# A change to a kernel

A Trainium2 kernel in raw Bass. Each change is traced through the code before it is run; then its result is given, and at the end why.

## The inputs

From the reference program:

~~~python
kernel_name = 'mk_conv_seq_d2_conv_nchw384_r4_236d52'
~~~

The reference program's inputs, by name, type and shape:

~~~text
x: float32 [32, 96, 16, 16]
L0_conv_qkv_w: float32 [96, 288]
L0_conv_qkv_b: float32 [288]
L0_conv_proj_w: float32 [96, 96]
L0_conv_proj_b: float32 [96]
L0_conv_rel_bias: float32 [225, 12]
L0_conv_norm1_g: float32 [96]
L0_conv_norm1_b: float32 [96]
L0_conv_norm2_g: float32 [96]
L0_conv_norm2_b: float32 [96]
L0_conv_fc1_w: float32 [96, 384]
L0_conv_fc1_b: float32 [384]
L0_conv_fc2_w: float32 [384, 96]
L0_conv_fc2_b: float32 [96]
L1_conv_ln_g: float32 [96, 16, 16]
L1_conv_ln_b: float32 [96, 16, 16]
L1_conv_wq_p: float32 [8, 12, 12]
L1_conv_bq_p: float32 [8, 12]
L1_conv_wq_d: float32 [96, 1, 3, 3]
L1_conv_bq_d: float32 [96]
L1_conv_wk_p: float32 [8, 12, 12]
L1_conv_bk_p: float32 [8, 12]
L1_conv_wk_d: float32 [96, 1, 3, 3]
L1_conv_bk_d: float32 [96]
L1_conv_wv_p: float32 [8, 12, 12]
L1_conv_bv_p: float32 [8, 12]
L1_conv_wv_d: float32 [96, 1, 3, 3]
L1_conv_bv_d: float32 [96]
L1_conv_alpha: float32 [8]
L1_conv_w_f: float32 [96, 96]
L1_conv_b_f: float32 [96]
~~~

## The kernel

This version passes the check below. Parts that the changes do not touch are left out, as marked.

~~~python
from contextlib import ExitStack
import numpy as np
import concourse.bass as bass
from concourse import mybir
ALU = mybir.AluOpType
ACT = mybir.ActivationFunctionType
AX_X = mybir.AxisListType.X
F32 = mybir.dt.float32
B, C, H, W = 32, 96, 16, 16
N = H * W
HEADS, HD = 12, 8
WS, SS = 8, 4
WN = WS * WS
GROUP = 4
NG = HEADS // GROUP
PAIRS = 2
HP = HEADS // 2
SC = HEADS * WN
VC = HD + 1
HID = 4 * C
HT = HID // 128
REL = 2 * WS - 1
NH2, HC = 8, 12
SET_HEADS = 3
SET = SET_HEADS * HC
SETS = -(-NH2 // SET_HEADS)
EPS = 1e-5
SCALE = HD ** -0.5
PADW = W + 2
SIDE = 3
TAPS = SIDE * SIDE
STACK = SIDE * SET + SIDE + 1
ROWS = H * PADW
CHUNK = 2 * N
BLOCKED = -1e30
def need(engine, semaphore, count):
# ... lines 37 to 46 stand in the diff
    if between:
        between()
    with engine.Fori(1, B // 2 - tail) as i:
        step(i * 2, i, 0)
        step(i * 2 + 1, i, 1)
    for half in range(B // 2 - tail, B // 2):
        step(half * 2, half, 0)
        step(half * 2 + 1, half, 1)
def real(t):
    return not isinstance(t, int) or 0 <= t < B
def past(t):
    return isinstance(t, int) and t >= B
def is_image(t, other):
    return isinstance(t, int) and t == other
def build(nc, a, debug=None):
    ctx = ExitStack()
    with ctx:
        def sb(name, shape, dt=F32):
            return ctx.enter_context(nc.sbuf_tensor(name, shape, dt))
        def sem(name):
            return ctx.enter_context(nc.semaphore(name))
        stream = sb("stream", [C, B * N])
        ident = sb("ident", [128, 128])
        center = sb("center", [C, C])
        average = sb("average", [C, C])
        w = {name: sb(name, shape) for name, shape in (
            ("fc1", [C, HID]), ("fc2", [128, HT, C]), ("fc1_b", [128, HT]), ("fc2_b", [C, 1]),
            ("norm2_g", [C, 1]), ("norm2_b", [C, 1]),
            ("ln_g", [C, N]), ("ln_b", [C, N]),
            ("point", [3 * SET, SETS, SET]), ("point_b", [3 * SET, SETS]),
            ("taps", [3 * SET, SETS, TAPS]), ("taps_b", [3 * SET, SETS]),
            ("final", [C, C]), ("final_b", [C, 1]), ("alpha", [C, 1]),
            ("block_mask", [C, C]))}
        weights_in = sem("weights_in")
        zeroed_points = sem("zeroed_points")
        with ExitStack() as p1:
            window_attention(nc, p1, a, sem, stream, ident, center, average, w, weights_in, zeroed_points)
# ... lines 84 to 86 left out
        mixed = sb("mixed", [C, B * N])
        stats = sb("stats", [C, B, 6])
# ... lines 89 to 95 left out
def dump(nc, sem, stream, out):
    done = sem("dumped")
    with nc.Block() as block:
        @block.sync
        def _(sp):
            for t in range(B):
                sp.dma_start(out[t].rearrange("c h w -> c (h w)"), stream[:, t * N:(t + 1) * N]).then_inc(done, 16)
            sp.wait_ge(done, 16 * B)
# ... lines 104 to 116 left out
        (w["ln_g"][:, :], a["L1_conv_ln_g"].rearrange("c h w -> c (h w)")),
        (w["ln_b"][:, :], a["L1_conv_ln_b"].rearrange("c h w -> c (h w)")),
        (w["final"][:, :], a["L1_conv_w_f"]),
        (w["final_b"][:, :], column("L1_conv_b_f")),
        (w["block_mask"][:, :], a["c_block_mask"]),
    ]
    loads += [(w["fc1_b"][:, k:k + 1], column("L0_conv_fc1_b", k, 128)) for k in range(HT)]
    for k, n in enumerate("qkv"):
        for j in range(SET_HEADS):
            at = slice(j * HC, (j + 1) * HC)
            heads = a[f"L1_conv_w{n}_p"][j::SET_HEADS]
            loads.append((w["point"][k * SET + j * HC:k * SET + (j + 1) * HC, 0:heads.shape[0], at],
                          heads.rearrange("s o c -> o s c")))
        for name, flat in (("point_b", a[f"L1_conv_b{n}_p"].rearrange("h (c a) -> (h c) a", a=1)),
                           ("taps", a[f"L1_conv_w{n}_d"].rearrange("c a i j -> c (a i j)")),
                           ("taps_b", a[f"L1_conv_b{n}_d"].rearrange("(c a) -> c a", a=1))):
            for g in range(SETS):
                count = min(SET, C - g * SET)
                loads.append((w[name][k * SET:k * SET + count, g] if name == "taps" else
                              w[name][k * SET:k * SET + count, g:g + 1], flat[g * SET:g * SET + count]))
    loads += [(w["alpha"][h * HC:(h + 1) * HC, :],
               a["L1_conv_alpha"][h:h + 1].rearrange("(b a) -> b a", a=1).to_broadcast((HC, 1))) for h in range(NH2)]
    return loads
def window_attention(nc, ctx, a, sem, stream, ident, center, average, w_late, weights_in, zeroed_points):
    def sb(name, shape, dt=F32):
        return ctx.enter_context(nc.sbuf_tensor(name, shape, dt))
    def bank(name, count=1):
        return ctx.enter_context(nc.psum_tensor(name, [128, count, 512], F32))
    head_mask = sb("head_mask", [C, GROUP])
    shift_mask = sb("shift_mask", [128, PAIRS, WN])
    rel_rows = sb("rel_rows", [128, WN, HEADS])
    bias = sb("bias", [128, PAIRS, SC])
    w_in = sb("w_in", [C, 3 * C])
    w_qkv = sb("w_qkv", [C, 3 * C])
    w_proj = sb("w_proj", [C, C])
    cols = sb("cols", [C, 7])
    b_q = sb("b_q", [C, 1])
    b_k = sb("b_k", [C, 1])
    b_v = sb("b_v", [C, 1])
    b_kj = sb("b_kj", [C, GROUP])
    b_proj = sb("b_proj", [C, 1])
    x_in = sb("x_in", [C, 2, N])
    squares = sb("squares", [C, N])
    log_var = sb("log_var", [C, N])
    eps = sb("eps", [C, 1])
    rstd = sb("rstd", [C, N])
    normed = sb("normed", [C, 2 * PAIRS, 2, WN])
    q_sb = sb("q_sb", [C, N])
    k_blocks = sb("k_blocks", [C, GROUP, N])
    v_blocks = sb("v_blocks", [128, 2, PAIRS, HP + 2, 2, 2, VC])
    scores = sb("scores", [128, PAIRS, SC])
    peak = sb("peak", [128, PAIRS, HEADS])
    probs_t = sb("probs_t", [128, SC])
    recip = sb("recip", [128, HEADS])
    heads_out = sb("heads_out", [128, C])
    out_t = sb("out_t", [C, 2, N])
    ps_scores = bank("ps_scores", NG)
    ps_probs = bank("ps_probs", 2)
    ps_out = bank("ps_out")
# ... lines 176 to 184 stand in the diff
    ps_ot = ps_out[0:C, 0, 384:512]
    consts_in = sem("consts_in")
    rel_in = sem("rel_in")
    set_up = sem("set_up")
    pe_set = sem("pe_set")
    zeroed = sem("zeroed")
# ... lines 191 to 197 stand in the diff
    block = ctx.enter_context(nc.Block())
    @block.sync
    def _(sp):
        for dst, src in (
            (ident[:, :], a["c_ident"]), (center[:, :], a["c_center"]), (average[:, :], a["c_average"]),
            (head_mask[:, :], a["c_head_mask"]), (shift_mask[:, :, :], a["c_shift_mask"]),
            (w_in[:, :], a["L0_conv_qkv_w"]), (w_proj[:, :], a["L0_conv_proj_w"]),
            (cols[:, 0:1], a["L0_conv_norm1_g"].rearrange("(c a) -> c a", a=1)),
            (cols[:, 1:2], a["L0_conv_norm1_b"].rearrange("(c a) -> c a", a=1)),
            *((cols[:, 2 + k:3 + k], a["L0_conv_qkv_b"][k * C:(k + 1) * C].rearrange("(c a) -> c a", a=1))
              for k in range(3)),
            (cols[:, 5:6], a["L0_conv_proj_b"].rearrange("(c a) -> c a", a=1)),
        ):
            sp.dma_start(dst, src).then_inc(consts_in, 16)
        late = weight_loads(a, w_late)
        def step(t, half, par):
            need(sp, s["rolled"], (t - 1) * 3)
            xt = x[bass.ds(t, 1)] if not isinstance(t, int) else x[t:t + 1]
            xt = xt.rearrange("a c h w -> c (a h w)")
            sp.dma_start(x_in[:, par, 0:N - SS * W], xt[:, SS * W:N]).then_inc(x_landed[par], 16)
            sp.dma_start(x_in[:, par, N - SS * W:N], xt[:, 0:SS * W]).then_inc(x_landed[par], 16)
        def load_late_weights():
            sp.wait_ge(zeroed_points, 4)
# ... lines 221 to 226 stand in the diff
        nc.gpsimd.memset(w_late["point"][:, :, :], 0.0).then_inc(zeroed_points, 1)
        nc.gpsimd.memset(w_late["taps"][:, :, :], 0.0).then_inc(zeroed_points, 1)
        nc.gpsimd.memset(w_late["point_b"][:, :], 0.0).then_inc(zeroed_points, 1)
        nc.gpsimd.memset(w_late["taps_b"][:, :], 0.0).then_inc(zeroed_points, 1)
        nc.gpsimd.memset(v_blocks[:, :, :, :, :, :, :], 0.0).then_inc(zeroed, 1)
        nc.gpsimd.memset(eps[:, :], EPS).then_inc(zeroed, 1)
        pool.wait_ge(zeroed, 2)
        for e in range(2):
            for par in range(2):
                nc.gpsimd.memset(v_blocks[64 * e:64 * e + 64, par, :, :, :, e, HD:VC], 1.0).then_inc(zeroed, 1)
        def subtract_peak(t, p):
            u = t * 2 + p
            pool.wait_ge(s["peak_ready"], u + 1)
            sc = scores[:, p, :].rearrange("p (h m) -> p h m", m=WN)
            nc.gpsimd.tensor_tensor(sc, sc, peak[:, p, :].unsqueeze(2).to_broadcast((128, HEADS, WN)),
                                    ALU.subtract).then_inc(s["shifted"], 1)
        def step(t, half, par):
            subtract_peak(t, 0)
            subtract_peak(t, 1)
        image_loop(pool, step)
    @block.scalar
    def _(act):
        table = a["L0_conv_rel_bias"]
        for half in range(2):
            for y in range(WS):
                runs = bass.AP(table.tensor, y * REL * HEADS, [[HEADS, WS], [REL * HEADS, WS], [1, WS * HEADS]])
                at = half * WN + y * WS
                act.dma_start(rel_rows[at:at + WS, :, :].rearrange("p (r c) h -> p r (c h)", r=WS),
                              runs).then_inc(rel_in, 16)
        def square(t):
            act.wait_ge(s["centred_ready"], t + 1)
            need(act, s["var_ready"], t)
            nc.scalar.activation(squares[:, :], centred, ACT.Square).then_inc(s["squares_ready"], 1)
        def inverse_deviation(t):
            act.wait_ge(s["var_ready"], t + 1)
            need(act, s["rstd_ready"], t)
            nc.scalar.activation(log_var[:, :], ps_var, ACT.Ln, bias=eps[:, 0:1]).then_inc(s["log_ready"], 1)
# ... lines 264 to 276 stand in the diff
        def copy_turned(t, p):
# ... lines 278 to 284 stand in the diff
            nc.scalar.copy(out_t[:, par, p * 2 * WN:(p + 1) * 2 * WN], ps_ot).then_inc(s["ot_copied"], 1)
        nc.scalar.preload_act_table_set("natural_log_exp_and_others")
        act.wait_ge(zeroed, 6)
        act.wait_ge(set_up, 7)
# ... lines 289 to 307 stand in the diff
    @block.vector
    def _(dve):
        def fold(k):
            dve.wait_ge(set_up, k)
        dve.wait_ge(consts_in, 16 * 13)
        nc.vector.tensor_scalar(w_qkv[:, :], w_in[:, :], cols[:, 0:1], None, ALU.mult).then_inc(set_up, 1)
        dve.wait_ge(pe_set, 3)
        nc.vector.tensor_tensor(b_q[:, :], ps_a[0:C, 0, 0:1], cols[:, 2:3], ALU.add).then_inc(set_up, 1)
        nc.vector.tensor_tensor(b_k[:, :], ps_a[0:C, 0, 1:2], cols[:, 3:4], ALU.add).then_inc(set_up, 1)
        nc.vector.tensor_tensor(b_v[:, :], ps_a[0:C, 0, 2:3], cols[:, 4:5], ALU.add).then_inc(set_up, 1)
        fold(3)
        nc.vector.tensor_scalar(b_q[:, :], b_q[:, :], SCALE, None, ALU.mult).then_inc(set_up, 1)
        nc.vector.tensor_scalar(b_kj[:, :], head_mask[:, :], b_k[:, 0:1], None, ALU.mult).then_inc(set_up, 1)
        dve.wait_ge(pe_set, 4)
        nc.vector.tensor_tensor(b_proj[:, :], ps_b[0:C, 0, 0:1], cols[:, 5:6], ALU.add).then_inc(set_up, 1)
        dve.wait_ge(rel_in, 16 * 2 * WS)
        for p in range(PAIRS):
            nc.vector.tensor_tensor(bias[:, p, :].rearrange("p (h m) -> p h m", m=WN),
                                    rel_rows[:, ::-1, :].rearrange("p m h -> p h m"),
                                    shift_mask[:, p, :].unsqueeze(1).to_broadcast((128, HEADS, WN)),
                                    ALU.add).then_inc(set_up, 1)
        dve.wait_ge(zeroed, 6)
        def roll(t, half, par):
            dve.wait_ge(x_landed[par], (half + 1) * 32)
            src = grid(x_in[:, par, :])
            dst = windows(stream[:, bass.ds(t * N, N)])
            for w, c0, n, at in ((0, 0, WS, SS), (1, 0, SS, WS + SS), (1, SS, SS, 0)):
                nc.vector.tensor_copy(dst[:, :, w, :, c0:c0 + n],
                                      src[:, :, at:at + n].rearrange("p (a r) c -> p a r c", a=2)).then_inc(s["rolled"], 1)
        def normalise(t):
            dve.wait_ge(s["rstd_ready"], t + 1)
            need(dve, s["v_ready"], t)
            def twice(ap):
                return ap.rearrange("p (w m) -> p w m", m=WN).unsqueeze(2).to_broadcast((C, 2 * PAIRS, 2, WN))
# ... lines 342 to 361 stand in the diff
            need(dve, s["turned"], u - 1)
            nc.vector.tensor_tensor(scores[:, p, :].rearrange("p (g c) -> p g c", g=NG),
                                    ps_scores[:, :, 0:GROUP * WN],
                                    bias[:, p, :].rearrange("p (g c) -> p g c", g=NG), ALU.add).then_inc(s["biased"], 1)
            dve.wait_ge(s["biased"], u + 1)
            need(dve, s["shifted"], u - 1)
            nc.vector.tensor_reduce(peak[:, p, :], scores[:, p, :].rearrange("p (h m) -> p h m", m=WN),
                                    AX_X, ALU.max).then_inc(s["peak_ready"], 1)
        def weigh_heads(t, p):
            u = t * 2 + p
            dve.wait_ge(s["pv_ready"], u + 1)
            need(dve, s["heads_ready"], u * 2)
            for w in range(2):
                rows = slice(64 * w, 64 * w + 64)
                nc.vector.reciprocal(recip[rows, :].rearrange("p (q e) -> p q e", e=2),
                                     ps_pv[rows, :, w, :, HD]).then_inc(s["recip_ready"], 1)
            dve.wait_ge(s["recip_ready"], (u + 1) * 2)
            need(dve, s["ot_ready"], u)
            for w in range(2):
                rows = slice(64 * w, 64 * w + 64)
                r = recip[rows, :].rearrange("p (q e) -> p q e", e=2).unsqueeze(3).to_broadcast((64, HP, 2, HD))
                nc.vector.tensor_tensor(heads_out[rows, :].rearrange("p (q e d) -> p q e d", q=HP, e=2),
                                        ps_pv[rows, :, w, :, 0:HD], r, ALU.mult).then_inc(s["heads_ready"], 1)
        def add_residual(t):
            dve.wait_ge(s["proj_ready"], t + 1)
            dst = stream[:, bass.ds(t * N, N)]
# ... lines 388 to 412 stand in the diff
        pe.wait_ge(consts_in, 16 * 13)
        for k in range(3):
            nc.tensor.matmul(ps_a[0:C, 0, k:k + 1], w_in[:, k * C:(k + 1) * C], cols[:, 1:2],
                             start=True, stop=True, skip_group_check=True).then_inc(pe_set, 1)
        pe.wait_ge(set_up, 4)
        nc.tensor.matmul(ps_b[0:C, 0, 0:1], w_proj[:, :], b_v[:, 0:1], start=True, stop=True).then_inc(pe_set, 1)
# ... lines 419 to 440 stand in the diff
                                      skip_group_check=True)
            mm.then_inc(s["v_ready"], 1)
# ... lines 443 to 450 stand in the diff
                for w in range(2):
                    tokens = slice((2 * p + w) * WN, (2 * p + w + 1) * WN)
                    q, k = q_sb[ch, tokens], k_blocks[ch, :, tokens]
                    mm = nc.tensor.matmul(ps_scores[64 * w:64 * w + 64, g, 0:GROUP * WN], q, k, start=True, stop=True)
            mm.then_inc(s["scores_ready"], 1)
        def turn(t, p):
            u = t * 2 + p
# ... lines 458 to 464 stand in the diff
            u = t * 2 + p
            pe.wait_ge(s["turned_copied"], u + 1)
            pe.wait_ge(s["v_copied"], (t + 1) * 4)
            need(pe, s["ot_copied"], u)
            for q in range(HP):
                mm = nc.tensor.matmul(ps_out[:, 0, q * 4 * VC:(q + 3) * 4 * VC], probs_t[:, q * 128:(q + 1) * 128],
                                      v_blocks[:, par, p, q:q + 3, :, :, :].rearrange("p q w e c -> p (q w e c)"),
                                      start=True, stop=True, skip_group_check=True)
            mm.then_inc(s["pv_ready"], 1)
        def turn_heads(t, p):
            u = t * 2 + p
            pe.wait_ge(s["heads_ready"], (u + 1) * 2)
            nc.tensor.transpose(ps_ot, heads_out[:, :], ident[:, :]).then_inc(s["ot_ready"], 1)
        def project(t, par, vs):
            pe.wait_ge(s["ot_copied"], (t + 1) * 2)
            pe.wait_ge(s["v_copied"], vs * 4)
            nc.tensor.matmul(ps_proj, w_proj[:, :], out_t[:, par, :], start=True, stop=True).then_inc(s["proj_ready"], 1)
# ... lines 482 to 508 stand in the diff
def chunk_loop(engine, step):
    n = B * N // CHUNK
    step(0, 0, 0)
    step(1, 0, 1)
    with engine.Fori(1, n // 2 - 1) as i:
        step(i * 2, i, 0)
        step(i * 2 + 1, i, 1)
    step(n - 2, n // 2 - 1, 0)
    step(n - 1, n // 2 - 1, 1)
def mlp(nc, ctx, sem, stream, mixed, stats, center, average, w):
    CHUNKS = B * N // CHUNK
    def sb(name, shape, dt=F32):
        return ctx.enter_context(nc.sbuf_tensor(name, shape, dt))
    with ExitStack() as norm:
        ps_centred = norm.enter_context(nc.psum_tensor("ps_centred", [128, 2, CHUNK], F32))
        ps_var = norm.enter_context(nc.psum_tensor("ps_var2", [128, 2, CHUNK], F32))
        squares, log_var, rstd = (norm.enter_context(nc.sbuf_tensor(n, [C, 2, CHUNK], F32))
                                  for n in ("squares2", "log_var2", "rstd2"))
        eps = norm.enter_context(nc.sbuf_tensor("eps2", [C, 1], F32))
        eps_set = sem("eps_set")
        s = {n: sem(n + "_2") for n in ("centred_ready", "squares_ready", "var_ready", "log_ready",
                                        "rstd_ready", "normed_ready")}
        with nc.Block() as block:
            @block.gpsimd
            def _(pool):
                nc.gpsimd.memset(eps[:, :], EPS).then_inc(eps_set, 1)
            @block.tensor
            def _(pe):
                def centre(k, par):
                    need(pe, s["normed_ready"], k - 1)
                    nc.tensor.matmul(ps_centred[0:C, par, :], center[:, :], stream[:, bass.ds(k * CHUNK, CHUNK)],
                                     start=True, stop=True).then_inc(s["centred_ready"], 1)
                def spread(k, par):
                    pe.wait_ge(s["squares_ready"], k + 1)
                    need(pe, s["log_ready"], k - 1)
                    nc.tensor.matmul(ps_var[0:C, par, :], average[:, :], squares[:, par, :],
                                     start=True, stop=True).then_inc(s["var_ready"], 1)
                def step(k, half, par):
                    if not is_image(k, CHUNKS - 1):
                        centre(k + 1, 1 - par)
                    spread(k, par)
                centre(0, 0)
                chunk_loop(pe, step)
            @block.scalar
            def _(act):
                act.wait_ge(eps_set, 1)
                def square(k, par):
                    act.wait_ge(s["centred_ready"], k + 1)
                    need(act, s["var_ready"], k - 1)
                    nc.scalar.activation(squares[:, par, :], ps_centred[0:C, par, :],
                                         ACT.Square).then_inc(s["squares_ready"], 1)
                def step(k, half, par):
                    if not is_image(k, CHUNKS - 1):
                        square(k + 1, 1 - par)
                    act.wait_ge(s["var_ready"], k + 1)
                    need(act, s["rstd_ready"], k - 1)
                    nc.scalar.activation(log_var[:, par, :], ps_var[0:C, par, :], ACT.Ln,
                                         bias=eps[:, 0:1]).then_inc(s["log_ready"], 1)
                    act.wait_ge(s["log_ready"], k + 1)
                    need(act, s["normed_ready"], k - 1)
                    nc.scalar.activation(rstd[:, par, :], log_var[:, par, :], ACT.Exp,
                                         scale=-0.5).then_inc(s["rstd_ready"], 1)
                nc.scalar.preload_act_table_set("natural_log_exp_and_others")
                square(0, 0)
                chunk_loop(act, step)
            @block.vector
            def _(dve):
                def step(k, half, par):
                    dve.wait_ge(s["rstd_ready"], k + 1)
                    nc.vector.tensor_tensor(mixed[:, bass.ds(k * CHUNK, CHUNK)], ps_centred[0:C, par, :],
                                            rstd[:, par, :], ALU.mult).then_inc(s["normed_ready"], 1)
# ... lines 580 to 585 left out
    ps_y = ctx.enter_context(nc.psum_tensor("ps_y", [128, 2, CHUNK], F32))
    set_up = sem("set_up_mlp")
# ... lines 588 to 592 left out
    def _(pe):
        for k in range(HT):
            nc.tensor.matmul(ps_y[:, 0, k:k + 1], w["fc1"][:, k * 128:(k + 1) * 128], w["norm2_b"][:, :],
                             start=True, stop=True, skip_group_check=True).then_inc(pe_set, 1)
        pe.wait_ge(set_up, 2)
# ... lines 598 to 602 left out
        def down(k, par):
            need(pe, s["sum_ready"], k - 1)
            for h in range(HT):
                pe.wait_ge(s["gelu_ready"], k * HT + h + 1)
                mm = nc.tensor.matmul(ps_y[0:C, par, :], w["fc2"][:, h, :], hidden[:, par, h, :],
                                      start=(h == 0), stop=(h == HT - 1))
            mm.then_inc(s["y_ready"], 1)
# ... lines 610 to 616 left out
    def _(act):
        act.wait_ge(set_up, 2)
        def step(k, half, par):
            need(act, s["y_ready"], k - 1)
            for h in range(HT):
                act.wait_ge(s["hidden_ready"], k * HT + h + 1)
                nc.scalar.activation(hidden[:, par, h, :], ps_hidden[:, par * HT + h, :], ACT.Gelu,
                                     bias=fc1_b[:, h:h + 1]).then_inc(s["gelu_ready"], 1)
        chunk_loop(act, step)
    @block.vector
    def _(dve):
        nc.vector.tensor_scalar(fc1[:, :], w["fc1"][:, :], w["norm2_g"][:, 0:1], None, ALU.mult).then_inc(set_up, 1)
        dve.wait_ge(pe_set, HT)
        nc.vector.tensor_tensor(fc1_b[:, :], ps_y[:, 0, 0:HT], w["fc1_b"][:, :], ALU.add).then_inc(set_up, 1)
        def step(k, half, par):
            dve.wait_ge(s["y_ready"], k + 1)
            need(dve, s["mixed_ready"], (k - 1) * 2 * QUARTERS)
            nc.vector.scalar_tensor_tensor(out=summed[:, par, :], in0=ps_y[0:C, par, :], scalar=w["fc2_b"][:, 0:1],
                                           in1=stream[:, bass.ds(k * CHUNK, CHUNK)],
                                           op0=ALU.add, op1=ALU.add).then_inc(s["sum_ready"], 1)
            dve.wait_ge(s["sum_ready"], k + 1)
            for j in range(2):
                src = windows(summed[:, par, j * N:(j + 1) * N])
                dst = mixed[:, bass.ds(k * CHUNK + j * N, N)].rearrange("p (a r b c) -> p a r b c", a=4, r=SS, b=4)
                blocks, order = (slice(1, 4, 2), slice(0, 3, 2)), (slice(None), slice(None, None, -1))
                for top in range(2):
                    for left in range(2):
                        rows, cs = slice(top * SS, top * SS + SS), slice(left * SS, left * SS + SS)
                        nc.vector.tensor_copy(
                            dst[:, blocks[top], :, blocks[left], :].rearrange("p a r b c -> p a b r c"),
                            src[:, order[top], order[left], rows, cs]).then_inc(s["mixed_ready"], 1)
# ... lines 648 to 651 left out
def channel_attention(nc, ctx, sem, mixed, stats, ident, average, w, stack_ones, out):
    def sb(name, shape, dt=F32):
        return ctx.enter_context(nc.sbuf_tensor(name, shape, dt))
    def bank(name, count=1):
        return ctx.enter_context(nc.psum_tensor(name, [128, count, 512], F32))
    moments = sb("moments", [C, B, 2])
    mean2 = sb("mean2", [C, B, 2])
    mean = sb("mean", [C, B])
    spread2 = sb("spread2", [C, B, 2])
    log_var = sb("log_var3", [C, B])
# ... lines 662 to 682 left out
    padded_x = nc.dram_tensor("padded_x", (B, SETS * SET, PADW * PADW), F32, kind="Internal").ap()
# ... lines 684 to 690 left out
    ps_moments = ps_y_bank[0:C, 0, 0:2 * B]
# ... lines 692 to 705 left out
    s = {n: sem(n + "_3") for n in (
        "moment_ready", "scaled", "gained", "normed", "x_padded", "conv_ready", "evacuated", "tok_ready",
# ... lines 708 to 710 left out
    def pads_zeroed(engine):
        engine.wait_ge(zeroed, 3)
    block = ctx.enter_context(nc.Block())
    @block.sync
    def _(sp):
        sp.dma_start(x_stack[SIDE * SET:STACK, :, :, :], stack_ones).then_inc(ones_in, 16)
        pads_zeroed(sp)
        def write(t, par):
            pads_zeroed(sp)
            sp.wait_ge(s["x_padded"], t + 1)
            sp.dma_start(padded_x[bass.ds(t, 1)].rearrange("a p m -> (a p) m"), x_pad[:, par, :, :].rearrange("p r c -> p (r c)")).then_inc(written[par], 16)
        def stack(t, half, par):
            pads_zeroed(sp)
            sp.wait_ge(written[par], (half + 1) * 16)
            need(sp, s["conv_ready"], (t - 1) * SETS)
            for i in range(SIDE):
                sp.dma_start(x_stack[i * SET:(i + 1) * SET, par, :, :],
                             padded_x[bass.ds(t, 1), :, i * PADW:i * PADW + ROWS].rearrange("a (s c) m -> (a c) s m", c=SET)
                             ).then_inc(stacked[par], 16)
        def store(t, par):
            pads_zeroed(sp)
            sp.wait_ge(s["y_ready"], t + 1)
            sp.dma_start(out[bass.ds(t, 1)].rearrange("a c h w -> c (a h w)"), y_sb[:, par, :]).then_inc(out_done[par], 16)
# ... lines 734 to 745 left out
        image_loop(sp, step, tail=2)
        store(B - 1, 1)
        for par in range(2):
            sp.wait_ge(out_done[par], 16 * (B // 2))
# ... lines 750 to 755 left out
    def _(act):
# ... lines 757 to 759 left out
        nc.scalar.activation(log_var[:, :], spread2[:, :, 0], ACT.Ln, scale=0.5, bias=eps[:, 0:1]).then_inc(log_set, 1)
        act.wait_ge(log_set, 1)
        nc.scalar.activation(moments[:, :, 0], log_var[:, :], ACT.Exp, scale=-0.5).then_inc(rstd_set, 1)
        act.wait_ge(moments_set, 8)
        def scale(t):
            pads_zeroed(act)
            need(act, s["scaled"], t)
            nc.scalar.copy(moment[:, :], moments[:, bass.ds(t, 1), :].rearrange("p a b -> p (a b)")).then_inc(s["moment_ready"], 1)
# ... lines 768 to 770 left out
            nc.scalar.activation(x_scaled[:, :], mixed[:, bass.ds(t * N, N)], ACT.Identity, bias=moment[:, 1:2],
                                 scale=moment[:, 0:1]).then_inc(s["scaled"], 1)
        def pad_x(t, par):
            pads_zeroed(act)
            act.wait_ge(s["normed"], t + 1)
            nc.scalar.copy(x_pad[0:C, par, 1:H + 1, 1:W + 1], grid(mixed[:, bass.ds(t * N, N)])).then_inc(s["x_padded"], 1)
        def evacuate(t, half, par, g):
# ... lines 778 to 780 left out
            nc.scalar.copy(qkv[:, par, g, :], ps_qkv[0:3 * SET, g, 0:N]).then_inc(s["evacuated"], 1)
# ... lines 782 to 788 left out
        def exponent(t):
            act.wait_ge(s["neg_ready"], t + 1)
            need(act, s["recip_ready"], t)
            nc.scalar.activation(logits[:, :], logits[:, :], ACT.Exp, bias=neg_peak[:, 0:1],
                                 accum_out=row_sum[:, 0:1]).then_inc(s["exp_ready"], 1)
        def copy_av(t):
            act.wait_ge(s["av_ready"], t + 1)
            need(act, s["final_ready"], t)
            nc.scalar.copy(av_sb[:, :], ps_av).then_inc(s["av_copied"], 1)
        scale(0)
        pad_x(0, 0)
        scale(1)
        pad_x(1, 1)
        for g in range(SETS):
            act.wait_ge(weights_turned, SIDE * (g + 1))
            nc.scalar.copy(conv_w[:, g, :, :], ps_qkv[0:STACK, g, 0:SIDE * 3 * SET].rearrange("p (j m) -> p j m", j=SIDE)).then_inc(weights_copied, 1)
        act.wait_ge(weights_turned, SIDE * SETS + 1)
        nc.scalar.copy(final_w[:, :], ps_gram).then_inc(weights_copied, 1)
        scale(2)
        pad_x(2, 0)
        scale(3)
        for g in range(SETS):
            evacuate(0, 0, 0, g)
        def step(t, half, par):
# ... lines 813 to 819 left out
            if not past(t + 4):
                scale(t + 4)
# ... lines 822 to 825 left out
        image_loop(act, step, tail=2)
        copy_av(B - 1)
    @block.vector
    def _(dve):
# ... lines 830 to 833 left out
        nc.vector.tensor_tensor(mean[:, :], mean2[:, :, 0], mean2[:, :, 1], ALU.add).then_inc(moments_set, 1)
        dve.wait_ge(moments_set, 2)
        nc.vector.tensor_scalar(mean[:, :], mean[:, :], 0.5, None, ALU.mult).then_inc(moments_set, 1)
        dve.wait_ge(moments_set, 3)
        nc.vector.tensor_tensor(mean2[:, :, :], means, mean[:, :].unsqueeze(2).to_broadcast((C, B, 2)),
                                ALU.subtract).then_inc(moments_set, 1)
        dve.wait_ge(moments_set, 4)
        nc.vector.tensor_tensor(spread2[:, :, :], mean2[:, :, :], mean2[:, :, :], ALU.mult).then_inc(moments_set, 1)
        dve.wait_ge(moments_set, 5)
        nc.vector.scalar_tensor_tensor(out=spread2[:, :, :], in0=deviations, scalar=2.0 / N, in1=spread2[:, :, :],
                                       op0=ALU.mult, op1=ALU.add).then_inc(moments_set, 1)
        dve.wait_ge(moments_pe, 2)
        nc.vector.tensor_reduce(spread2[:, :, 0], ps_moments.rearrange("p (t e) -> p t e", e=2), AX_X,
                                ALU.add).then_inc(moments_set, 1)
        dve.wait_ge(rstd_set, 1)
        nc.vector.scalar_tensor_tensor(out=moments[:, :, 1], in0=mean[:, :], scalar=-1.0, in1=moments[:, :, 0],
                                       op0=ALU.mult, op1=ALU.mult).then_inc(moments_set, 1)
        def affine(t, half, par):
            dve.wait_ge(s["scaled"], t + 1)
            need(dve, s["normed"], t)
            nc.vector.tensor_tensor(x_gained[:, :], x_scaled[:, :], w["ln_g"][:, :], ALU.mult).then_inc(s["gained"], 1)
            dve.wait_ge(s["gained"], t + 1)
            need(dve, written[par], half * 16)
            nc.vector.tensor_tensor(mixed[:, bass.ds(t * N, N)], x_gained[:, :], w["ln_b"][:, :],
                                    ALU.add).then_inc(s["normed"], 1)
# ... lines 859 to 864 left out
        def make_logits(t):
            dve.wait_ge(s["gram_ready"], t + 1)
            need(dve, s["attn_ready"], t)
            nc.vector.scalar_tensor_tensor(out=logits[:, :], in0=ps_gram, scalar=recip_alpha[:, 0:1],
                                           in1=w["block_mask"][:, :], op0=ALU.mult, op1=ALU.add).then_inc(s["logits_ready"], 1)
# ... lines 870 to 874 left out
            nc.vector.tensor_scalar(neg_peak[:, :], peak[:, :], -1.0, None, ALU.mult).then_inc(s["neg_ready"], 1)
        def normalise(t):
            dve.wait_ge(s["exp_ready"], t + 1)
            nc.vector.reciprocal(recip_sum[:, :], row_sum[:, :]).then_inc(s["recip_ready"], 1)
            dve.wait_ge(s["recip_ready"], t + 1)
            need(dve, s["av_ready"], t)
            nc.vector.tensor_scalar(attn[:, :], logits[:, :], recip_sum[:, 0:1], None, ALU.mult).then_inc(s["attn_ready"], 1)
        def finish(t, half, par):
            dve.wait_ge(s["final_ready"], t + 1)
            need(dve, out_done[par], half * 16)
            nc.vector.scalar_tensor_tensor(out=y_sb[:, par, :], in0=ps_y, scalar=w["final_b"][:, 0:1],
                                           in1=mixed[:, bass.ds(t * N, N)], op0=ALU.add, op1=ALU.add).then_inc(s["y_ready"], 1)
        affine(0, 0, 0)
        dve.wait_ge(zeroed, 3)
        for g in range(SETS):
            taps = w["taps"][:, g, :].rearrange("p (i j) -> p j i", i=SIDE)
            nc.vector.tensor_tensor(products[:, g, :, 0:SIDE * SET].rearrange("p j (i c) -> p j i c", i=SIDE),
                                    w["point"][:, g, :].unsqueeze(1).unsqueeze(1).to_broadcast((3 * SET, SIDE, SIDE, SET)),
                                    taps.unsqueeze(3).to_broadcast((3 * SET, SIDE, SIDE, SET)),
                                    ALU.mult).then_inc(products_set, 1)
            nc.vector.tensor_scalar(products[:, g, :, SIDE * SET:SIDE * SET + SIDE], taps, w["point_b"][:, g:g + 1], None,
                                    ALU.mult).then_inc(products_set, 1)
# ... lines 897 to 901 left out
        def step(t, half, par):
# ... lines 903 to 908 left out
            normalise(t)
        image_loop(dve, step, tail=2)
        finish(B - 1, B // 2 - 1, 1)
    @block.tensor
    def _(pe):
# ... lines 914 to 924 left out
        def convolve(t, half, par, g):
            pe.wait_ge(stacked[par], (half + 1) * 16 * SHIFT_LOADS)
            need(pe, s["evacuated"], (t - 1) * SETS + g + 1)
            for j in range(SIDE):
                mm = nc.tensor.matmul(ps_qkv[0:3 * SET, g, 0:N], conv_w[:, g, j, :],
                                      grid(x_stack[:, par, g, :], PADW)[:, :, j:j + W],
                                      start=(j == 0), stop=(j == SIDE - 1))
            mm.then_inc(s["conv_ready"], 1)
        def turn_tokens(t, par):
            need(pe, s["tok_copied"], t * 2)
            for g in range(SETS):
                pe.wait_ge(s["evacuated"], t * SETS + g + 1)
                for n in range(2):
                    mm = nc.tensor.transpose(ps_tok[:, n, g, :], qkv[0:2 * SET, par, g, n * 128:(n + 1) * 128],
                                             ident[0:2 * SET, 0:2 * SET])
            mm.then_inc(s["tok_ready"], 1)
        def gram(t):
            pe.wait_ge(s["tok_copied"], (t + 1) * 2)
            need(pe, s["logits_ready"], t)
            for n in range(2):
                mm = nc.tensor.matmul(ps_gram, tokens[:, n, 1, 0:C], tokens[:, n, 0, 0:C], start=(n == 0), stop=(n == 1))
            mm.then_inc(s["gram_ready"], 1)
# ... lines 947 to 968 left out
        image_loop(pe, step, tail=2)
        finalise(B - 1)
# ... lines 971 to 976 left out
def constants():
    f = np.float32
    head_mask = np.zeros((C, GROUP), f)
    for c in range(C):
        head_mask[c, (c // HD) % GROUP] = 1
    region = np.repeat([0, 1, 2], [H - WS, WS - SS, SS])
    label = region[:, None] * 3 + region[None, :]
    shift = np.zeros((2, WN, PAIRS, WN), f)
    for p in range(PAIRS):
# ... lines 986 to 991 left out
    return {
# ... lines 993 to 996 left out
        "c_head_mask": head_mask,
        "c_shift_mask": shift.reshape(128, PAIRS, WN),
        "c_block_mask": np.where(head[:, None] == head[None, :], 0.0, BLOCKED).astype(f),
    }
def kernel(**inputs):
# ... lines 1002 to 1009 left out
    args["out"] = nc.dram_tensor("out_0", (B, C, H, W), F32, kind="ExternalOutput").ap()
# ... lines 1011 to 1013 left out
~~~

## The check

Each version is built for the chip and then run in the instruction-level simulator with its race detector on. The run must end, and the outputs must be finite and agree with the reference within bounds. A version can fail by a data race, a semaphore race, a deadlock, NaN or inf, wrong values, a read of memory that it has not written, or a refusal by the build. The simulator fills memory that was never written with NaN and refuses most reads of bytes that still belong to an earlier tile. The race detector takes semaphore waits and drains, with what follows from them, as order. Queue order serves between TensorE's matmuls and transposes, except in the row-tile case below; on another engine it does not order a compute instruction's write after an earlier compute instruction's read, whatever the distance. It also counts as data races, when nothing orders them, two engines on one PSUM bank and 32-partition quadrant, reads included; two matmuls from different row tiles of one tiling mode into one bank and quadrant; and two Pool instructions in which different Q7 cores both read or both write the same 16 partitions, the cores being counted from each operand's start partition. A wait on an engine's compute instruction covers its earlier compute instructions. Most reads of SBUF or PSUM bytes last written under another tensor's name are refused, padding included.

## Change 1, to the kernel above

~~~diff
--- before.py
+++ after.py
@@ -37,10 +37,10 @@
     if isinstance(count, int) and count <= 0:
         return
     engine.wait_ge(semaphore, count)
-def led_image_loop(engine, step):
+def led_image_loop(engine, step, tail=1):
     step(-2, -1, 0)
     step(-1, -1, 1)
-    image_loop(engine, step)
+    image_loop(engine, step, tail)
 def image_loop(engine, step, tail=1, between=None):
     step(0, 0, 0)
     step(1, 0, 1)
@@ -176,9 +176,9 @@
     ps_a = bank("ps_a")
     ps_b = bank("ps_b")
     centred = ps_a[0:C, 0, 0:N]
-    ps_q = ps_a[0:C, 0, 0:N]
-    ps_k = ps_a[0:C, 0, N:2 * N]
-    ps_var = ps_b[0:C, 0, 0:N]
+    ps_var = ps_a[0:C, 0, N:2 * N]
+    ps_k = ps_a[0:C, 0, 0:N]
+    ps_q = ps_probs[0:C, 1, 512 - N:512]
     ps_v = ps_b[:, 0, 0:2 * PAIRS * C].rearrange("p (w c) -> p w c", c=C)
     ps_proj = ps_b[0:C, 0, 0:N]
     ps_pv = ps_out[:, 0, 0:HP * 4 * VC].rearrange("p (q w e c) -> p q w e c", q=HP, w=2, e=2)
@@ -191,7 +191,7 @@
     x_landed = [sem("x_landed0"), sem("x_landed1")]
     s = {n: sem(n) for n in (
         "rolled", "centred_ready", "squares_ready", "var_ready", "log_ready", "rstd_ready", "normed_ready",
-        "qk_ready", "q_copied", "k_copied_act", "k_copied_dve", "v_ready", "v_copied",
+        "q_ready", "k_ready", "q_copied", "k_copied", "v_ready", "v_copied",
         "scores_ready", "biased", "peak_ready", "shifted", "probs_ready", "turned", "turned_copied",
         "pv_ready", "recip_ready", "heads_ready", "ot_ready", "ot_copied", "proj_ready", "residual_done")}
     x = a["x"]
@@ -221,6 +221,7 @@
             for dst, src in late:
                 sp.dma_start(dst, src).then_inc(weights_in, 16)
         image_loop(sp, step, between=load_late_weights)
+        sp.wait_ge(weights_in, 16 * len(late))
         sp.wait_ge(weights_in, 16 * len(late))
     @block.gpsimd
     def _(pool):
@@ -264,13 +265,18 @@
             act.wait_ge(s["log_ready"], t + 1)
             need(act, s["normed_ready"], t)
             nc.scalar.activation(rstd[:, :], log_var[:, :], ACT.Exp, scale=-0.5).then_inc(s["rstd_ready"], 1)
-        def copy_q_k(t):
-            act.wait_ge(s["qk_ready"], t + 1)
+        def copy_q(t):
+            act.wait_ge(s["q_ready"], t + 1)
             need(act, s["scores_ready"], t * 2)
             nc.scalar.activation(q_sb[:, :], ps_q, ACT.Identity, bias=b_q[:, 0:1], scale=SCALE).then_inc(s["q_copied"], 1)
-            for j in range(2):
-                nc.scalar.activation(k_blocks[:, j, :], ps_k, ACT.Identity, bias=b_kj[:, j:j + 1],
-                                     scale=head_mask[:, j:j + 1]).then_inc(s["k_copied_act"], 1)
+        def copy_v(t, par):
+            act.wait_ge(s["v_ready"], t + 1)
+            need(act, s["pv_ready"], (t - 1) * 2)
+            for e in range(2):
+                src = ps_v[64 * e:64 * e + 64].rearrange("p w (q e d) -> p w q e d", q=HP, e=2)
+                for p in range(PAIRS):
+                    nc.scalar.copy(v_blocks[64 * e:64 * e + 64, par, p, 0:HP, :, e, 0:HD],
+                                   src[:, 2 * p:2 * p + 2, :, e, :].rearrange("p w q d -> p q w d")).then_inc(s["v_copied"], 1)
         def exponent(t, p):
             act.wait_ge(s["shifted"], t * 2 + p + 1)
             nc.scalar.activation(scores[:, p, :], scores[:, p, :], ACT.Exp).then_inc(s["probs_ready"], 1)
@@ -278,7 +284,7 @@
             u = t * 2 + p
             act.wait_ge(s["turned"], u + 1)
             need(act, s["pv_ready"], u)
-            nc.scalar.copy(probs_t[:, :].rearrange("p (k c) -> p k c", k=2), ps_probs[:, :, 0:SC // 2]).then_inc(s["turned_copied"], 1)
+            nc.scalar.copy(probs_t[:, :], ps_probs[:, :, :].rearrange("p k c -> p (k c)")[:, 0:SC]).then_inc(s["turned_copied"], 1)
         def copy_ot(t, p, par):
             act.wait_ge(s["ot_ready"], t * 2 + p + 1)
             need(act, s["proj_ready"], t - 1)
@@ -289,19 +295,22 @@
         def step(t, half, par):
             if real(t):
                 copy_ot(t, 0, par)
+            if real(t + 2):
+                square(t + 2)
+            if real(t):
                 copy_turned(t, 1)
             if real(t + 2):
-                square(t + 2)
+                inverse_deviation(t + 2)
             if real(t + 1):
                 exponent(t + 1, 0)
-            if real(t + 2):
-                inverse_deviation(t + 2)
             if real(t):
                 copy_ot(t, 1, par)
+            if real(t + 2):
+                copy_q(t + 2)
             if real(t + 1):
                 copy_turned(t + 1, 0)
             if real(t + 2):
-                copy_q_k(t + 2)
+                copy_v(t + 2, par)
             if real(t + 1):
                 exponent(t + 1, 1)
         led_image_loop(act, step)
@@ -342,20 +351,11 @@
             nc.vector.tensor_tensor(normed[:, :, :, :], twice(centred), twice(rstd[:, :]),
                                     ALU.mult).then_inc(s["normed_ready"], 1)
         def copy_k(t):
-            dve.wait_ge(s["qk_ready"], t + 1)
-            dve.wait_ge(s["k_copied_act"], (t + 1) * 2)
+            dve.wait_ge(s["k_ready"], t + 1)
             need(dve, s["scores_ready"], t * 2)
-            for j in range(2, GROUP):
+            for j in range(GROUP):
                 nc.vector.tensor_scalar(k_blocks[:, j, :], ps_k, b_k[:, 0:1], head_mask[:, j:j + 1],
-                                        ALU.add, ALU.mult).then_inc(s["k_copied_dve"], 1)
-        def copy_v(t, par):
-            dve.wait_ge(s["v_ready"], t + 1)
-            need(dve, s["pv_ready"], (t - 1) * 2)
-            for e in range(2):
-                src = ps_v[64 * e:64 * e + 64].rearrange("p w (q e d) -> p w q e d", q=HP, e=2)
-                for p in range(PAIRS):
-                    nc.vector.tensor_copy(v_blocks[64 * e:64 * e + 64, par, p, 0:HP, :, e, 0:HD],
-                                          src[:, 2 * p:2 * p + 2, :, e, :].rearrange("p w q d -> p q w d")).then_inc(s["v_copied"], 1)
+                                        ALU.add, ALU.mult).then_inc(s["k_copied"], 1)
         def add_bias(t, p):
             u = t * 2 + p
             dve.wait_ge(s["scores_ready"], u + 1)
@@ -388,25 +388,24 @@
             nc.vector.scalar_tensor_tensor(out=dst, in0=ps_proj, scalar=b_proj[:, 0:1], in1=dst,
                                            op0=ALU.add, op1=ALU.add).then_inc(s["residual_done"], 1)
         def step(t, half, par):
-            if real(t + 2):
-                roll(t + 2, half + 1, par)
             if real(t + 1):
                 add_bias(t + 1, 0)
             if real(t - 1):
                 add_residual(t - 1)
+            if real(t + 3):
+                roll(t + 3, half + 1 + par, 1 - par)
+            if real(t + 2):
+                normalise(t + 2)
             if real(t):
                 weigh_heads(t, 1)
-            if real(t + 2):
-                normalise(t + 2)
             if real(t + 1):
                 add_bias(t + 1, 1)
             if real(t + 2):
                 copy_k(t + 2)
             if real(t + 1):
                 weigh_heads(t + 1, 0)
-            if real(t + 2):
-                copy_v(t + 2, par)
-        led_image_loop(dve, step)
+        roll(0, 0, 0)
+        led_image_loop(dve, step, tail=2)
         add_residual(B - 1)
     @block.tensor
     def _(pe):
@@ -419,22 +418,21 @@
         pe.wait_ge(set_up, 7)
         def centre(t):
             pe.wait_ge(s["rolled"], (t + 1) * 3)
-            need(pe, s["q_copied"], t)
-            need(pe, s["k_copied_dve"], t * 2)
+            need(pe, s["k_copied"], t * GROUP)
             nc.tensor.matmul(centred, center[:, :], stream[:, bass.ds(t * N, N)],
                              start=True, stop=True).then_inc(s["centred_ready"], 1)
         def spread(t):
             pe.wait_ge(s["squares_ready"], t + 1)
-            need(pe, s["residual_done"], t - 2)
             nc.tensor.matmul(ps_var, average[:, :], squares[:, :], start=True, stop=True).then_inc(s["var_ready"], 1)
         def make_q_k(t):
             pe.wait_ge(s["normed_ready"], t + 1)
-            nc.tensor.matmul(ps_q, w_qkv[:, 0:C], normed[:, :, 0, :], start=True, stop=True)
-            nc.tensor.matmul(ps_k, w_qkv[:, C:2 * C], normed[:, :, 0, :], start=True, stop=True,
-                             skip_group_check=True).then_inc(s["qk_ready"], 1)
+            need(pe, s["turned_copied"], (t - 1) * 2)
+            nc.tensor.matmul(ps_q, w_qkv[:, 0:C], normed[:, :, 0, :], start=True, stop=True,
+                             skip_group_check=True).then_inc(s["q_ready"], 1)
+            nc.tensor.matmul(ps_k, w_qkv[:, C:2 * C], normed[:, :, 0, :], start=True, stop=True).then_inc(s["k_ready"], 1)
         def make_v(t):
             pe.wait_ge(s["normed_ready"], t + 1)
-            pe.wait_ge(s["log_ready"], t + 1)
+            need(pe, s["residual_done"], t - 2)
             for w in range(2 * PAIRS):
                 twice = normed[:, w, :, :].rearrange("p e m -> p (e m)")
                 mm = nc.tensor.matmul(ps_v[:, w, :], twice, w_qkv[:, 2 * C:3 * C], start=True, stop=True,
@@ -443,8 +441,7 @@
         def score(t, p):
             u = t * 2 + p
             pe.wait_ge(s["q_copied"], t + 1)
-            pe.wait_ge(s["k_copied_act"], (t + 1) * 2)
-            pe.wait_ge(s["k_copied_dve"], (t + 1) * 2)
+            pe.wait_ge(s["k_copied"], (t + 1) * GROUP)
             need(pe, s["biased"], u)
             for g in range(NG):
                 ch = slice(32 * g, 32 * g + 32)
@@ -458,7 +455,9 @@
             pe.wait_ge(s["probs_ready"], u + 1)
             need(pe, s["turned_copied"], u)
             for q in range(HP):
-                mm = nc.tensor.transpose(ps_probs[:, q // 3, (q % 3) * 128:(q % 3 + 1) * 128],
+                if q == 4:
+                    pe.wait_ge(s["q_copied"], min(t + 3 - p, B) if isinstance(t, int) else t + 3 - p)
+                mm = nc.tensor.transpose(ps_probs[:, q // 4, (q % 4) * 128:(q % 4 + 1) * 128],
                                          scores[:, p, q * 128:(q + 1) * 128], ident[:, :])
             mm.then_inc(s["turned"], 1)
         def weigh(t, p, par):
@@ -482,27 +481,29 @@
         def step(t, half, par):
             if real(t):
                 turn_heads(t, 0)
+            if real(t + 2):
+                centre(t + 2)
+            if real(t):
                 turn(t, 1)
             if real(t - 1):
                 project(t - 1, 1 - par, B if is_image(t, B - 1) else t + 2)
             if real(t + 2):
-                centre(t + 2)
+                spread(t + 2)
             if real(t):
                 weigh(t, 1, par)
-            if real(t + 2):
-                spread(t + 2)
             if real(t + 1):
                 score(t + 1, 1)
             if real(t):
                 turn_heads(t, 1)
+            if real(t + 2):
+                make_q_k(t + 2)
             if real(t + 1):
                 turn(t + 1, 0)
             if real(t + 2):
-                make_q_k(t + 2)
+                make_v(t + 2)
             if real(t + 1):
                 weigh(t + 1, 0, 1 - par)
             if real(t + 2):
-                make_v(t + 2)
                 score(t + 2, 0)
         led_image_loop(pe, step)
         project(B - 1, 1, B)
~~~

### Trace

1. The hunks, in order.
- `led_image_loop` gains `tail` and passes it on.
- PSUM views: `ps_var` moves to `ps_a` columns 256:512, `ps_k` to `ps_a` 0:256 (over `centred`), `ps_q` to `ps_probs` bank 1, columns 256:512.
- Semaphores: `q_ready`, `k_ready` and `k_copied` replace `qk_ready`, `k_copied_act` and `k_copied_dve`.
- SP: a second `sp.wait_ge(weights_in, ...)`.
- ACT: `copy_q_k` becomes `copy_q`; `copy_v` moves here from DVE; `copy_turned` reads `ps_probs` flat 0:768; the step is reordered.
- DVE: `copy_k` writes all four blocks; `copy_v` goes; the step rolls t + 3; `roll(0, 0, 0)` precedes the loop; tail=2.
- PE: waits of `centre`, `spread`, `make_q_k`, `make_v` and `score` change; `turn` packs four transposes in bank 0 and two in bank 1 with a new wait at q == 4; the step is reordered.

2. Loop bounds with tail=2 on DVE. `Fori(1, 14)` covers t = 2..27, so symbolic t + 3 reaches at most 30. The integer tail 28..31 rolls 31 at t = 28 and skips 32 at t = 29, because `real(32)` is false. Parities: t = -2 gives `roll(1, 0, 1)`; t = -1 gives `roll(2, 1, 0)`; t = 0 gives `roll(3, 1, 1)`. Each wait `(half + 1) * 32` matches the image's turn in its `x_in` slot. SP loads image t only after `rolled` reaches (t - 1) * 3, which is image t - 2. This closes.

3. Does bank `ps_a` hold a collision? For image t: centre, square (ACT read), spread after `squares_ready`, Ln (ACT read) after `var_ready`, Exp after `log_ready`, normalise (DVE read) after `rstd_ready`, the K matmul after `normed_ready`, `copy_k` after `k_ready`. The next centre waits `need(pe, s["k_copied"], t * GROUP)`. Every change of engine has a wait, and the chain is linear, so reads and writes cannot overlap. The set-up reads of `ps_a` and `ps_b` end before `pe.wait_ge(set_up, 7)` passes. The bank is safe.

4. Bank `ps_b`: `make_v(t+2)` waits `residual_done` of t, so image t - 1's projection has been read. `project(t-1)` waits `v_copied` of (t + 2) * 4, and `copy_v` makes four increments per image (two e, two p), so V through image t + 1 is out of the bank. In step -1, where no project runs, an ACT completion reached through the `q_copied` wait for image 1 would cover `copy_v(0)`, which ACT issues earlier. No conflict is printed here.

5. The operands of the moved copies. ScalarE may read PSUM and write SBUF; the Trainium skill's PSUM page gives both accesses. `v_blocks` was zeroed and given its ones by Pool, and ACT passes `act.wait_ge(zeroed, 6)` before its loop. `b_q` is covered by ACT's `set_up` wait. DVE's `copy_k` uses `b_k` and `head_mask`, both loaded or computed earlier. The flat `ps_probs` read takes 512 columns from bank 0 and 256 from bank 1, matching q // 4 and q % 4. All legal.

6. Sharing bank 1 of `ps_probs`. Transposes q = 4, 5 fill columns 0:256; Q fills 256:512. `make_q_k(t+2)` waits `turned_copied` of (t + 1) * 2, so units 0..2t+1 have been copied; the last is `turn(t, 1)`, already issued in that step. The transposes must then not run while ACT reads Q, hence the new line: `pe.wait_ge(s["q_copied"], min(t + 3 - p, B) if isinstance(t, int) else t + 3 - p)`. Can that count be reached?

7. Count the increments. `copy_q(t)` has one activation with `.then_inc(s["q_copied"], 1)`, so after image m the value is m + 1. In PE step t, `turn(t, 1)` runs before `make_q_k(t + 2)`; its count is t + 3 - 1 = t + 2, which is Q through image t + 1, made one step earlier. That one is reachable.
The other call is `turn(t + 1, 0)`, after `make_q_k(t + 2)`. Inside, the parameter is t + 1, so the count is (t + 1) + 3 - 0 = t + 4. The largest value reachable is t + 3, since image t + 2 is the latest Q issued. The wait is one too high.

8. By hand, first trips. PE step -2: no turn; `centre(0)`, `spread(0)`, `make_q_k(0)`, `make_v(0)`, `score(0, 0)`. ACT copies Q 0: `q_copied` = 1. PE step -1: `centre(1)`, `spread(1)`, `score(0, 1)`, `make_q_k(1)`, then `turn(0, 0)`. ACT in its step -1 does square 1, inverse deviation 1, `exponent(0, 0)`, `copy_q(1)`: `q_copied` = 2. Transposes q = 0..3 issue; at q == 4 the wait is min(0 + 3 - 0, 32) = 3.
The third increment needs `make_q_k(2)`, which PE issues only in step 0, behind this wait in its own stream. ACT meanwhile stops in `copy_turned(0, 0)` at `act.wait_ge(s["turned"], u + 1)`, because `mm.then_inc(s["turned"], 1)` follows transpose 5. `copy_q(2)` lies after that on ACT too. Nothing else increments `q_copied`.

9. Could an earlier wait already stall, or save it? `score(0, 1)` needs `biased` 1, from `add_bias(0, 0)` at the head of DVE step -1, whose input `score(0, 0)` is issued in step -2. `copy_q(1)` needs `scores_ready` 2, from `score(0, 1)`. `exponent(0, 0)` needs `shifted` 1, from Pool after `peak_ready`. All come, so PE does arrive at the wait of 3. The cap B is no help: it bites only for the last images.

10. Does a race show before that point? Up to step -1, `q_sb` and `k_blocks` are rewritten only after `scores_ready` 2; `normed` only after `v_ready` 1; `squares` after `var_ready`; `rstd` after `normed_ready`; `scores` buffers p = 0 and 1 are separate. ACT's read of Q 1 in bank 1 is concurrent only with transposes into bank 0 and DVE reads of `ps_scores`, other banks. No race is found in the printed lines.

11. The added duplicate `weights_in` wait repeats a satisfied condition, so it adds nothing.

12. Weighing: the buffer and bank reassignments hold up, but `turn(0, 0)` waits for a third Q copy when only two can have been made. This happens on every schedule, in the second lead step. The forecast is a hang: PE held on `q_copied`, ACT on `turned`, and the other engines behind them.

Verdict before the run: it deadlocks (chance of passing: 3 in 100).

### Result

The version deadlocked.

~~~text
DeadlockException: Deadlock detected!
simulate(): machine quiescent with 38 timeline(s) still parked — deadlock:
  core 0 I-1005: parked on SemWait { wait: SyncWait { sync_type: semaphore, id: 118, ant_name: Some("q_copied"), wait_mode: sem_ge_imm, wait_value: Some(3), wait_reg: None }, receive_overhead_ns: 29 }
  core 0 I-192: parked on SemWait { wait: SyncWait { sync_type: semaphore, id: 124, ant_name: Some("peak_ready"), wait_mode: sem_ge_imm, wait_value: Some(3), wait_reg: None }, receive_overhead_ns: 35 }
  core 0 I-283: parked on SemWait { wait: SyncWait { sync_type: semaphore, id: 127, ant_name: Some("turned"), wait_mode: sem_ge_imm, wait_value: Some(1), wait_reg: None }, receive_overhead_ns: 8 }
[cut]
~~~

## Trying a fix

Steps 7 and 8 found this: PE (I-1005) parks at `q_copied` 3 in `turn(0, 0)`, ACT (I-283) at `turned` 1. The message is cut. Both calls of `turn` need Q through image t + 1, so count t + 2 without `p`.

~~~diff
--- before.py
+++ after.py
@@ -457,5 +457,5 @@
             for q in range(HP):
                 if q == 4:
-                    pe.wait_ge(s["q_copied"], min(t + 3 - p, B) if isinstance(t, int) else t + 3 - p)
+                    pe.wait_ge(s["q_copied"], min(t + 2, B) if isinstance(t, int) else t + 2)
                 mm = nc.tensor.transpose(ps_probs[:, q // 4, (q % 4) * 128:(q % 4 + 1) * 128],
                                          scores[:, p, q * 128:(q + 1) * 128], ident[:, :])
~~~

With t + 2, `turn(0, 0)` waits for 2, which `copy_q(1)` supplies, and `turn(t, 1)` keeps its count. Every transpose into bank 1 still follows ACT's read of the latest Q. The symbolic counts end at 32 and the cap serves image 31. In the first steps this wait also covers `copy_v` before `make_v` rewrites `ps_b`. The risk is a second fault in the reordered steps that the hang hid; a walk through them shows none. Chance of passing: 88 in 100.

The patched version passed the check.

The run confirms that the patched counts can be reached and that the hang hid no second fault in this check; the patched version was not run on a chip. The patch cures the fault: transposes 4 and 5 still follow ACT's read of Q in the shared bank. It gives up no part of the change. No hunk was tested alone, so the pass proves none of them singly. The printed lines show no other place to mend.

## Why change 1 failed

The deciding rule is in the code: a wait cannot need an increment that depends on later work in its own stream. A chip would hang too (not run); the Trainium skill's page on debugging hangs lists an unsatisfiable set of semaphore waits among the causes.

Before the change no such wait was needed: `ps_q` lay in `ps_a`, so ACT's read of Q and the transposes into `ps_probs` used different banks.

The trace in hindsight. Step 7 decided it and step 8 counted it; both hold.

Step 4 is false in "reached through the `q_copied` wait for image 1": in the failing version the only `q_copied` wait between `make_q_k(1)` and `make_v(1)` asks for 3, which is image 2. What orders `make_v(1)` after `copy_v(0)` there is `normed_ready` 2, which follows `rstd_ready` 2, which ACT issues after `copy_v(0)`. In the patched version the wait for 2 covers it as well.

Step 10 is false in "concurrent only with": after `q_ready` 2 the K matmul of image 1 into `ps_a` and DVE's `copy_k(1)` read of `ps_a` may also overlap ACT's read of Q 1. Those are in another bank too, so its conclusion is not changed.

The result settles that the earlier waits in step 9 were met. The bank moves in steps 3 to 6 also stand in the patched version, which passed.

To carry over. When a wait is added inside a helper called from two places in a software-pipelined step, count at each call the increments that can come without any later work of the waiting engine, using the helper's own argument, and check the count in the step where each call first runs.
